# Reordering the per-tick stage lists of the tensor, scalar and vector engines in the layer-1 attention phase

A Trainium2 kernel in raw Bass, reviewed for correctness before it was run.

## The reference

~~~python
import numpy as np
import jax
import jax.numpy as jnp
def _softmax(x, axis=-1):
    return jax.nn.softmax(x, axis=axis)
def _gelu(x):
    return jax.nn.gelu(x, approximate=True)
def _silu(x):
    return jax.nn.silu(x)
def _sigmoid(x):
    return jax.nn.sigmoid(x)
def _layernorm(x, axis=-1, eps=1e-05):
    m = jnp.mean(x, axis=axis, keepdims=True)
    v = jnp.var(x, axis=axis, keepdims=True)
    return (x - m) / jnp.sqrt(v + eps)
def _scatter_add(tgt, idx, src, axis=0):
    return tgt.at[idx].add(src)
def _segment_sum(src, seg, n):
    return jax.ops.segment_sum(src, seg, n)
kernel_name = 'mk_xattn_ffn_d2_seqx_r8_440429'
def setup_inputs(seed: int=0):
    np.random.seed(seed)
    _w = jnp.asarray
    def _rec_inputs():
        import jax
        import jax.numpy as jnp
        _rk = jax.random.key(seed)
        x = -0.000125 + 0.9999 * jax.random.normal(jax.random.fold_in(_rk, 1), (32, 64, 512), jnp.float32)
        _lenS = 64 - jax.random.randint(jax.random.fold_in(_rk, 7), (32,), 0, max(1, 64 // 4) + 1, jnp.int32)
        _lenS2 = 64 - jax.random.randint(jax.random.fold_in(_rk, 8), (32,), 0, max(1, 64 // 4) + 1, jnp.int32)
        _ctx_4096P = jax.random.normal(jax.random.fold_in(_rk, 11), (32, 16, 512), jnp.float32)
        _ctx_4096c = jax.random.dirichlet(jax.random.fold_in(_rk, 511), 0.3 * jnp.ones((16,), jnp.float32), (32, 64))
        _ctx_4096t = jnp.einsum('bsk,bkd->bsd', _ctx_4096c, _ctx_4096P)
        _ctx_4096t = _ctx_4096t * jax.lax.rsqrt(jnp.mean(jnp.square(_ctx_4096t)) + 1e-12) * 0.953939
        ctx_4096 = -1.52775e-05 + 0.999936 * (_ctx_4096t + 0.3 * jax.random.normal(jax.random.fold_in(_rk, 611), (32, 64, 512), jnp.float32))
        return (x, ctx_4096)
    x, ctx_4096 = _rec_inputs()
    def _L0_xattn_setup():
        import jax, jax.numpy as jnp
        import numpy as np
        NUM_HEADS = 8
        def _proj(W, b, x):
            return jnp.einsum('oi,bil->bol', W, x) + b[:, None]
        key = jax.random.key(seed)
        ks = jax.random.split(key, 11)
        B, D, L = (16, 64, 512)
        s = 1.0 / np.sqrt(D).astype(np.float32)
        return {'x_query': jax.random.normal(ks[0], (B, D, L), jnp.float32), 'x_key': jax.random.normal(ks[1], (B, D, L), jnp.float32), 'x_value': jax.random.normal(ks[2], (B, D, L), jnp.float32), 'Wq': jax.random.normal(ks[3], (D, D), jnp.float32) * s, 'bq': jax.random.normal(ks[4], (D,), jnp.float32) * 0.01, 'Wk': jax.random.normal(ks[5], (D, D), jnp.float32) * s, 'bk': jax.random.normal(ks[6], (D,), jnp.float32) * 0.01, 'Wv': jax.random.normal(ks[7], (D, D), jnp.float32) * s, 'bv': jax.random.normal(ks[8], (D,), jnp.float32) * 0.01, 'Wo': jax.random.normal(ks[9], (D, D), jnp.float32) * s, 'bo': jax.random.normal(ks[10], (D,), jnp.float32) * 0.01}
    _L0_xattn_all = _L0_xattn_setup()
    _L0_xattn_in = {k: v for k, v in _L0_xattn_all.items() if k in ('Wq', 'bq', 'Wk', 'bk', 'Wv', 'bv', 'Wo', 'bo')}
    del _L0_xattn_all
    def _L0_ffn_setup():
        import jax, jax.numpy as jnp
        import numpy as np
        TOP_K = 2
        key = jax.random.key(seed)
        k0, k1, k2 = jax.random.split(key, 3)
        B, S, D, H, E = (4, 256, 512, 512, 8)
        sc = 1.0 / np.sqrt(D).astype(np.float32)
        x = jax.random.normal(k0, (B, S, D), dtype=jnp.float32)
        W_gate = jax.random.normal(k1, (D, E), dtype=jnp.float32) * sc
        b_gate = jnp.zeros((E,), dtype=jnp.float32)
        W_e = jax.random.normal(k2, (E, D, H), dtype=jnp.float32) * sc
        b_e = jnp.zeros((E, H), dtype=jnp.float32)
        return {'x': x, 'W_gate': W_gate, 'b_gate': b_gate, 'W_e': W_e, 'b_e': b_e}
    _L0_ffn_all = _L0_ffn_setup()
    _L0_ffn_in = {k: v for k, v in _L0_ffn_all.items() if k in ('W_gate', 'b_gate', 'W_e', 'b_e')}
    del _L0_ffn_all
    def _L1_xattn_setup():
        import jax, jax.numpy as jnp
        import numpy as np
        EMBED = 512
        HEADS = 32
        GROUP = 4
        KV_HEADS = HEADS // GROUP
        HEAD_DIM = EMBED // HEADS
        B, S = (2, 256)
        key = jax.random.key(seed)
        ks = jax.random.split(key, 7)
        scale = 0.02
        return {'queries': jax.random.normal(ks[0], (B, S, EMBED), dtype=jnp.float32), 'keys': jax.random.normal(ks[1], (B, S, EMBED), dtype=jnp.float32), 'values': jax.random.normal(ks[2], (B, S, EMBED), dtype=jnp.float32), 'Wq': jax.random.normal(ks[3], (EMBED, EMBED), dtype=jnp.float32) * scale, 'Wk': jax.random.normal(ks[4], (EMBED, KV_HEADS * HEAD_DIM), dtype=jnp.float32) * scale, 'Wv': jax.random.normal(ks[5], (EMBED, KV_HEADS * HEAD_DIM), dtype=jnp.float32) * scale, 'Wo': jax.random.normal(ks[6], (EMBED, EMBED), dtype=jnp.float32) * scale}
    _L1_xattn_all = _L1_xattn_setup()
    _L1_xattn_in = {k: v for k, v in _L1_xattn_all.items() if k in ('Wq', 'Wk', 'Wv', 'Wo')}
    del _L1_xattn_all
    def _L1_ffn_setup():
        import jax, jax.numpy as jnp
        import numpy as np
        HIDDEN = 512
        INTER = 1376
        BATCH, SEQ = (2, 256)
        key = jax.random.key(seed)
        ks = jax.random.split(key, 7)
        s_h = 1.0 / np.sqrt(HIDDEN)
        s_i = 1.0 / np.sqrt(INTER)
        return {'hidden_states': jax.random.normal(ks[0], (BATCH, SEQ, HIDDEN), dtype=jnp.float32), 'w_gate': jax.random.uniform(ks[1], (INTER, HIDDEN), jnp.float32, -s_h, s_h), 'b_gate': jax.random.uniform(ks[2], (INTER,), jnp.float32, -s_h, s_h), 'w_up': jax.random.uniform(ks[3], (INTER, HIDDEN), jnp.float32, -s_h, s_h), 'b_up': jax.random.uniform(ks[4], (INTER,), jnp.float32, -s_h, s_h), 'w_down': jax.random.uniform(ks[5], (HIDDEN, INTER), jnp.float32, -s_i, s_i), 'b_down': jax.random.uniform(ks[6], (HIDDEN,), jnp.float32, -s_i, s_i)}
    _L1_ffn_all = _L1_ffn_setup()
    _L1_ffn_in = {k: v for k, v in _L1_ffn_all.items() if k in ('w_gate', 'b_gate', 'w_up', 'b_up', 'w_down', 'b_down')}
    del _L1_ffn_all
    return {'x': x, 'ctx_4096': ctx_4096, 'L0_xattn_Wq': _L0_xattn_in['Wq'], 'L0_xattn_bq': _L0_xattn_in['bq'], 'L0_xattn_Wk': _L0_xattn_in['Wk'], 'L0_xattn_bk': _L0_xattn_in['bk'], 'L0_xattn_Wv': _L0_xattn_in['Wv'], 'L0_xattn_bv': _L0_xattn_in['bv'], 'L0_xattn_Wo': _L0_xattn_in['Wo'], 'L0_xattn_bo': _L0_xattn_in['bo'], 'L0_ffn_W_gate': _L0_ffn_in['W_gate'], 'L0_ffn_b_gate': _L0_ffn_in['b_gate'], 'L0_ffn_W_e': _L0_ffn_in['W_e'], 'L0_ffn_b_e': _L0_ffn_in['b_e'], 'L1_xattn_Wq': _L1_xattn_in['Wq'], 'L1_xattn_Wk': _L1_xattn_in['Wk'], 'L1_xattn_Wv': _L1_xattn_in['Wv'], 'L1_xattn_Wo': _L1_xattn_in['Wo'], 'L1_ffn_w_gate': _L1_ffn_in['w_gate'], 'L1_ffn_b_gate': _L1_ffn_in['b_gate'], 'L1_ffn_w_up': _L1_ffn_in['w_up'], 'L1_ffn_b_up': _L1_ffn_in['b_up'], 'L1_ffn_w_down': _L1_ffn_in['w_down'], 'L1_ffn_b_down': _L1_ffn_in['b_down']}
def reference(x, ctx_4096, L0_xattn_Wq, L0_xattn_bq, L0_xattn_Wk, L0_xattn_bk, L0_xattn_Wv, L0_xattn_bv, L0_xattn_Wo, L0_xattn_bo, L0_ffn_W_gate, L0_ffn_b_gate, L0_ffn_W_e, L0_ffn_b_e, L1_xattn_Wq, L1_xattn_Wk, L1_xattn_Wv, L1_xattn_Wo, L1_ffn_w_gate, L1_ffn_b_gate, L1_ffn_w_up, L1_ffn_b_up, L1_ffn_w_down, L1_ffn_b_down):
    import jax
    import jax.numpy as jnp
    def _L0_xattn_ref(x_query, x_key, x_value, Wq, bq, Wk, bk, Wv, bv, Wo, bo):
        import jax, jax.numpy as jnp
        import numpy as np
        NUM_HEADS = 8
        def _proj(W, b, x):
            return jnp.einsum('oi,bil->bol', W, x) + b[:, None]
        B, D, L = x_query.shape
        h = NUM_HEADS
        Lh = L // h
        q = _proj(Wq, bq, x_query)
        k = _proj(Wk, bk, x_key)
        v = _proj(Wv, bv, x_value)
        qh = q.reshape(B, D, h, Lh).transpose(2, 0, 1, 3)
        kh = k.reshape(B, D, h, Lh).transpose(2, 0, 1, 3)
        vh = v.reshape(B, D, h, Lh).transpose(2, 0, 1, 3)
        scale = 1.0 / jnp.sqrt(jnp.asarray(Lh, x_query.dtype))
        scores = jnp.einsum('hbdk,hbek->hbde', qh, kh) * scale
        p = jax.nn.softmax(scores, axis=-1)
        xh = jnp.einsum('hbde,hbek->hbdk', p, vh)
        x = xh.transpose(1, 2, 0, 3).reshape(B, D, L)
        return _proj(Wo, bo, x)
    def _L0_ffn_ref(x, W_gate, b_gate, W_e, b_e):
        import jax, jax.numpy as jnp
        import numpy as np
        TOP_K = 2
        logits = x @ W_gate + b_gate
        _, top_idx = jax.lax.top_k(logits, TOP_K)
        y_all = jax.nn.relu(jnp.einsum('bsd,edh->bseh', x, W_e) + b_e)
        y = jnp.take_along_axis(y_all, top_idx[..., None], axis=2)
        return y.mean(axis=2)
    def _L1_xattn_ref(queries, keys, values, Wq, Wk, Wv, Wo):
        import jax, jax.numpy as jnp
        import numpy as np
        EMBED = 512
        HEADS = 32
        GROUP = 4
        KV_HEADS = HEADS // GROUP
        HEAD_DIM = EMBED // HEADS
        B, S = (2, 256)
        b, s, _ = queries.shape
        q = (queries @ Wq).reshape(b, s, KV_HEADS, GROUP, HEAD_DIM)
        k = (keys @ Wk).reshape(b, s, KV_HEADS, HEAD_DIM)
        v = (values @ Wv).reshape(b, s, KV_HEADS, HEAD_DIM)
        scale = 1.0 / jnp.sqrt(jnp.asarray(HEAD_DIM, dtype=q.dtype))
        scores = jnp.einsum('bqhgd,bkhd->bhgqk', q, k) * scale
        attn = jax.nn.softmax(scores, axis=-1)
        out = jnp.einsum('bhgqk,bkhd->bqhgd', attn, v)
        out = out.reshape(b, s, EMBED)
        return out @ Wo
    def _L1_ffn_ref(hidden_states, w_gate, b_gate, w_up, b_up, w_down, b_down):
        import jax, jax.numpy as jnp
        import numpy as np
        HIDDEN = 512
        INTER = 1376
        BATCH, SEQ = (2, 256)
        gate = jax.nn.silu(jnp.einsum('bsh,ih->bsi', hidden_states, w_gate) + b_gate)
        up = jnp.einsum('bsh,ih->bsi', hidden_states, w_up) + b_up
        return jnp.einsum('bsi,hi->bsh', gate * up, w_down) + b_down
    x = x + _L0_xattn_ref(_layernorm(x, axis=-1), ctx_4096, ctx_4096, L0_xattn_Wq, L0_xattn_bq, L0_xattn_Wk, L0_xattn_bk, L0_xattn_Wv, L0_xattn_bv, L0_xattn_Wo, L0_xattn_bo)
    x = x + _L0_ffn_ref(_layernorm(x, axis=-1), L0_ffn_W_gate, L0_ffn_b_gate, L0_ffn_W_e, L0_ffn_b_e)
    x = x + _L1_xattn_ref(_layernorm(x, axis=-1), ctx_4096, ctx_4096, L1_xattn_Wq, L1_xattn_Wk, L1_xattn_Wv, L1_xattn_Wo)
    x = x + _L1_ffn_ref(_layernorm(x, axis=-1), L1_ffn_w_gate, L1_ffn_b_gate, L1_ffn_w_up, L1_ffn_b_up, L1_ffn_w_down, L1_ffn_b_down)
    return x
_drawn_inputs = setup_inputs
def setup_inputs(seed=0):
    import zlib
    import numpy as np
    out = dict(_drawn_inputs(seed))
    spreads = {'L0_ffn_b_gate': (0.0, 0.1), 'L0_ffn_b_e': (0.0, 0.1)}
    factors = {'L0_xattn_bq': 4.033,
     'L0_xattn_bk': 2.949,
     'L0_xattn_bv': 4.588,
     'L0_xattn_bo': 6.045,
     'L1_xattn_Wq': 8.0,
     'L1_xattn_Wk': 8.0,
     'L1_ffn_b_gate': 8.0,
     'L1_ffn_b_up': 8.0,
     'L1_ffn_b_down': 4.284}
    for name, (base, spread) in spreads.items():
        noise = np.random.default_rng([zlib.crc32(name.encode()), seed]).standard_normal(out[name].shape)
        drawn = base * np.exp(spread * noise) if base else spread * noise
        out[name] = jnp.asarray(drawn.astype(out[name].dtype))
    for name, factor in factors.items():
        out[name] = (out[name] * factor).astype(out[name].dtype)
    return out
~~~

## The kernel before

This version passed the check below.

Parts that the change does not touch are left out, as marked.

~~~python
import concourse.bass as bass
from concourse import mybir
from contextlib import ExitStack
F32 = mybir.dt.float32
F32R = mybir.dt.float32r
BF16 = mybir.dt.bfloat16
I32 = mybir.dt.int32
U32 = mybir.dt.uint32
ALU = mybir.AluOpType
ACT = mybir.ActivationFunctionType
AX = mybir.AxisListType
P = 128
BATCH, SEQ, DIM = 32, 64, 512
TILES = BATCH * SEQ // P
KD = DIM // P
EPS = 1e-5
H0 = 8
LH = DIM // H0
SCALE0 = LH ** -0.5
EXPERTS = 8
EW = KD * DIM
REGION = BATCH * SEQ + P
BLOCKS = 2 * TILES + EXPERTS - 1
KVH, GROUP, HD = 8, 4, 16
SCALE1 = HD ** -0.5
INTER = 1376
NI = -(-INTER // P)
TG = 4
# ... lines 29 to 38 left out
def upto(t, tiles):
    return min(t, tiles) if isinstance(t, int) else t
def pipelined(eng, tiles, stages):
    last_lag = max(lag for _, lag in stages)
    first = last_lag + 2 + last_lag % 2
# ... lines 44 to 56 left out
class Ctx:
# ... lines 58 to 60 left out
    def sb(self, name, shape, dt=F32):
        return self.stack.enter_context(self.nc.sbuf_tensor(self.prefix + name, shape, dt))
    def pb(self, name):
        return self.stack.enter_context(self.nc.psum_tensor(self.prefix + name, [P, 512], F32))
    def sem(self, name):
        self.sems.append(self.stack.enter_context(self.nc.semaphore(self.prefix + name)))
# ... lines 67 to 79 left out
def layer0_phase(nc, shared, a):
    with ExitStack() as stack:
# ... lines 82 to 116 left out
        po = stack.enter_context(nc.psum_tensor("a_po", [P, 2, 512], F32))
        N_CONST = 13
# ... lines 119 to 143 left out
        def _(sp):
# ... lines 145 to 171 left out
            def store_x1(t, p):
                after(sp, (x1_ready, t + 1), tick=sp_tick)
                sp.dma_start(shared["x1"][t, :, :], x_res[:, p, :]).then_inc(x1_stored[p], 16)
            pipelined(sp, TILES, [(load_residual, 3), (load_x, 0), (load_ctx, 0), (load_weights, 1), (store_x1, 4)])
            sp.wait_ge(pad_ready, 1)
            for e in range(EXPERTS):
# ... lines 178 to 183 left out
        def _(pool):
# ... lines 185 to 222 left out
            def scatter(t, p):
                after(pool, (at_ready, t + 1), tick=pool_tick)
                for k in range(2):
                    pool.indirect_dma_start(out=shared["xs"], out_offset=bass.IndirectOffsetOnAxis(ap=ati[:, p, k:k + 1], axis=0),
                                            in_=xn2[:, p, :], in_offset=None).then_inc(scattered[p], 16)
            pipelined(pool, TILES, [(scatter, 5), (scale_x, 0), (scale_x1, 3), (low_part, 2)])
            for i in range(2):
                pool.wait_ge(scattered[i], 16 * TILES)
        @block.scalar
        def _(act):
# ... lines 233 to 240 left out
            def norm_x1(t, p):
                after(act, (rs2_ready, t + 1), (xt_made, t - 1), (scattered[p], 2 * slot_full(t, p) - 32), tick=act_tick)
                act.activation(xn2[:, p, :], x_res[:, p, :], ACT.Identity, scale=rstd2[:, p, 0:1], bias=rstd2[:, p, 1:2]).then_inc(xn2_ready, 1)
            def exponent(t, p):
                after(act, (s_shifted, t + 1), tick=act_tick)
                act.activation(score[:, p, :], score[:, p, :], ACT.Exp, scale=SCALE0).then_inc(exp_done, 1)
            def keep_probT(t, p):
                after(act, (pt_made, t + 1), (o_made, t - 1), tick=act_tick)
                act.activation(probT[:, p, :], pt[:, :], ACT.Copy).then_inc(pt_kept, 1)
# ... lines 250 to 252 left out
            def high_part(t, p):
                after(act, (w_loaded[p], slot_full(t, p)), tick=act_tick)
                act.activation(shared["w_hi"][:, bass.ds(1024 * t, 1024)], wstage[:, p, :], ACT.Copy).then_inc(w_hi, 1)
            pipelined(act, TILES, [(keep_xT, 4), (keep_probT, 2), (keep_v, 1), (norm_x, 0), (norm_x1, 3), (exponent, 1), (high_part, 1)])
        @block.tensor
        def _(pe):
# ... lines 259 to 265 left out
            def make_v(t, p):
                after(pe, (v_kept, t), tick=pe_tick)
                pe.matmul(pv[:, :], wv[:, :], ctx_in[:, p, :], start=True, stop=True).then_inc(v_made, 1)
            def make_q(t, p):
                after(pe, (xn_ready, t + 1), (k_kept, t + 1), tick=pe_tick)
                for j in range(4):
# ... lines 272 to 286 left out
            def make_attn(t, p):
# ... lines 288 to 293 left out
                mm.then_inc(o_made, 1)
            def project(t, p):
                after(pe, (o_kept, t + 1), (x1_ready, t), tick=pe_tick)
                pe.matmul(py[:, :], wo[:, :], attn[:, p, :], start=True, stop=True).then_inc(y_made, 1)
# ... lines 298 to 307 left out
            def make_rank(t, p):
                after(pe, (both_ready, t + 1), (place_step, 5 * t - 2), tick=pe_tick)
                pe.matmul(pr[:, 0:8], before[:, :], both[:, p, :], start=True, stop=False)
                pe.matmul(pr[:, 0:8], ones[:, :], seenb[:, :], start=False, stop=True).then_inc(r_made, 1)
            pipelined(pe, TILES, [(make_q, 1), (transpose_x, 4), (make_rank, 5), (project, 3), (transpose_probs, 2), (make_logits, 4), (make_v, 1), (make_scores, 1), (make_attn, 2), (make_k, 0)])
            pe.wait_ge(at_ready, TILES)
            pe.matmul(pr[:, 0:8], ones[:, :], seenb[:, :], start=True, stop=True).then_inc(count_made, 1)
        @block.vector
        def _(dve):
# ... lines 317 to 332 left out
            bk4, bq4 = (b[:, :, :].rearrange("p (x a) o -> p x (a o)", x=1).to_broadcast([P, 4, P]) for b in (bk, bq))
            def max_scores(t, p):
                after(dve, (s_made, t + 1), tick=dve_tick)
                dve.tensor_reduce(smax[:, p, :], ps[:, :].rearrange("p (g e) -> p g e", g=8), AX.X, ALU.max).then_inc(max_step, 1)
            def shift_scores(t, p):
                after(dve, (pt_made, t - 1), (max_step, t + 1), tick=dve_tick)
                peak = smax[:, p, :].rearrange("p (g x) -> p g x", x=1).to_broadcast([P, 8, 64])
                dve.tensor_tensor(score[:, p, :].rearrange("p (g e) -> p g e", g=8), ps[:, :].rearrange("p (g e) -> p g e", g=8), peak, ALU.subtract).then_inc(s_shifted, 1)
            def heads():
                return po[:, :, 0:260].rearrange("p b (h l) -> p b h l", h=4)
            def invert_sums(t, p):
                after(dve, (o_made, t + 1), tick=dve_tick)
                dve.reciprocal(rsum[:, p, :, :], heads()[:, :, :, 64:65]).then_inc(sum_step, 1)
            def keep_attn(t, p):
                after(dve, (y_made, t - 1), (sum_step, t + 1), tick=dve_tick)
                dve.tensor_tensor(attn[:, p, :].rearrange("p (b h l) -> p b h l", b=2, h=4), heads()[:, :, :, 0:64],
# ... lines 349 to 385 left out
            def round_ranks(t, p):
                after(dve, (place_step, 5 * t + 5), (scattered[p], 2 * slot_full(t, p) - 32), tick=dve_tick)
                dve.tensor_copy(ati[:, p, :], at_kept[:, t, :]).then_inc(at_ready, 1)
            pipelined(dve, TILES, [(keep_q, 1), (add_region, 5), (pick_ranks, 5), (add_residual, 3), (sum_ranks, 5), (sum_x, 0), (round_ranks, 5), (sum_x1, 3), (average_x, 0), (average_x1, 3), (add_gate_bias, 4), (max_scores, 1), (sort_logits, 4), (shift_scores, 1), (find_experts, 4), (invert_sums, 2), (keep_attn, 2), (mark_experts, 4), (keep_k, 0), (add_marks, 4)])
            steps = [0]
            def then(ins):
# ... lines 392 to 428 left out
def expert_phase(nc, shared, b_e):
    with ExitStack() as stack:
# ... lines 431 to 446 left out
        def _(sp):
# ... lines 448 to 453 left out
            def store(b, p):
                after(sp, (result_made, b + 1), tick=sp_tick)
                sp.dma_start(y_v[b, :, :], result[:, p, :]).then_inc(stored[p], 16)
            pipelined(sp, BLOCKS, [(load, 0), (store, 3)])
            for i in range(2):
                sp.wait_ge(stored[i], 16 * ((BLOCKS + 1 - i) // 2))
# ... lines 460 to 463 left out
        def _(pe):
# ... lines 465 to 470 left out
            def multiply(b, p):
# ... lines 472 to 479 left out
                mm.then_inc(y_made, 1)
            pipelined(pe, BLOCKS, [(transpose_rows, 0), (multiply, 1)])
        @block.scalar
        def _(act):
# ... lines 484 to 486 left out
            def rectify(b, p):
                after(act, (biased_made, b + 1), (stored[p], slot_full(b, p) - 16), tick=act_tick)
                act.activation(result[:, p, :], biased[:, p, :], ACT.Relu, scale=0.5).then_inc(result_made, 1)
            pipelined(act, BLOCKS, [(keep_high, 0), (rectify, 1)])
        @block.vector
        def _(dve):
# ... lines 493 to 496 left out
            def add_bias(b, p):
                at = dve.value_load(table[0:1, 1, bass.ds(b, 1)], min_val=0, max_val=(EXPERTS - 1) * DIM)
                after(dve, (y_made, b + 1), (result_made, b - 1), tick=dve_tick)
                dve.tensor_tensor(biased[:, p, :], py[p][:, :], bias[:, bass.ds(at, DIM)], ALU.add).then_inc(biased_made, 1)
            pipelined(dve, BLOCKS, [(keep_low, 0), (add_bias, 1)])
GUC = 2 * KD * INTER // TILES
def layer1_phase(nc, shared, a):
    with ExitStack() as stack:
# ... lines 505 to 533 left out
        N_CONST = 6
# ... lines 535 to 539 left out
        def _(sp):
# ... lines 541 to 568 left out
            def store_norm(t, p):
                after(sp, (n_ready, t + 1), tick=sp_tick)
                sp.dma_start(shared["n3"][t, :, :], n_out[:, p, :]).then_inc(n_stored[p], 16)
            pipelined(sp, TILES, [(load_ctx, 1), (load_gate_up, 1), (store_x2, 2), (store_x3, 5), (store_norm, 5), (load_x2, 3), (load_x1, 0)])
            for i in range(2):
                sp.wait_ge(n_stored[i], 8 * TILES)
                sp.wait_ge(x3_stored[i], 8 * TILES)
        @block.gpsimd
        def _(pool):
# ... lines 578 to 590 left out
            pool.wait_ge(zeroed, 4)
            pool.affine_select(out=own_head[:, :], in_=own_head[:, :], compare_op=ALU.is_ge, fill=0.0,
                               base=HD - 1, pattern=[[HD, KVH]], channel_multiplier=-1).then_inc(const_made, 1)
            pool.wait_ge(const_made, N_CONST)
            def gather(t, p):
                after(pool, (x2_ready, t - 1), (y_loaded[p], 2 * slot_full(t, p) - 32), tick=pool_tick)
                pool.tensor_copy(y_at[:, p, :], shared["y_at"][:, bass.ds(2 * t, 2)]).then_inc(yat_ready, 1)
                after(pool, (yat_ready, t + 1), tick=pool_tick)
                for k in range(2):
                    pool.indirect_dma_start(out=y_in[:, p, k, :], out_offset=None, in_=shared["ys"],
                                            in_offset=bass.IndirectOffsetOnAxis(ap=y_at[:, p, k:k + 1], axis=0)).then_inc(y_loaded[p], 16)
            def add_first(t, p):
                after(pool, (x1_loaded[p], slot_full(t, p)), (y_loaded[p], 2 * slot_full(t, p)), tick=pool_tick)
                pool.tensor_tensor(x_in[:, p, :], x_in[:, p, :], y_in[:, p, 0, :], ALU.add).then_inc(x2_added, 1)
            def inverse_deviation(t, m, r, step, done):
                pool.tensor_scalar(m[:, 1:2], m[:, 1:2], EPS, None, ALU.add).then_inc(step, 1)
                after(pool, (step, 2 * t + 1), tick=pool_tick)
                pool.tensor_tensor(r[:, 0:1], m[:, 1:2], minus_half[:, :], ALU.pow).then_inc(step, 1)
                after(pool, (step, 2 * t + 2), tick=pool_tick)
                pool.tensor_scalar(r[:, 1:2], m[:, 0:1], -1.0, r[:, 0:1], ALU.mult, ALU.mult).then_inc(done, 1)
            def scale_x2(t, p):
                after(pool, (mv_ready, t + 1), (xn_ready, t - 1), tick=pool_tick)
                inverse_deviation(t, mv[:, p, :], rstd[:, p, :], rs_step, rs_ready)
            def scale_x3(t, p):
                after(pool, (mv3_ready, t + 1), (n_ready, t - 1), tick=pool_tick)
                inverse_deviation(t, mv3[:, p, :], rstd3[:, p, :], rs3_step, rs3_ready)
            def spread_keys(t, p):
                after(pool, (kt_kept, t + 1), (s_made, 4 * t - 4), tick=pool_tick)
                for b in range(2):
                    pool.tensor_tensor(keys[:, p, b, :].rearrange("p (h e) -> p h e", h=KVH),
                                       kT[:, p, 64 * b:64 * b + 64].rearrange("p (x e) -> p x e", x=1).to_broadcast([P, KVH, 64]),
                                       own_head[:, :].rearrange("p (h x) -> p h x", x=1).to_broadcast([P, KVH, 64]), ALU.mult).then_inc(keys_ready, 1)
            def low_part(t, p):
                after(pool, (gu_hi, t + 1), tick=pool_tick)
                dst = bass.ds(GUC * t, GUC)
                pool.tensor_tensor(shared["gu_lo"][:, dst], stage[:, p, 0:GUC], shared["gu_hi"][:, dst].bitcast(F32), ALU.subtract).then_inc(gu_lo, 1)
            pipelined(pool, TILES, [(add_first, 1), (scale_x2, 1), (scale_x3, 4), (gather, 0), (low_part, 2), (spread_keys, 2)])
        @block.scalar
        def _(act):
            for n in range(4):
                act.wait_ge(proj_loaded[n], 16)
                act.activation(proj_hi[:, n // 2, 1024 * (n % 2):1024 * (n % 2) + 1024], stage[:, n % 2, :], ACT.Copy).then_inc(proj_hi_made, 1)
            def keep_kT(t, p):
                after(act, (kv_made, t + 1), (keys_ready, 2 * t - 2), tick=act_tick)
                act.activation(kT[:, p, :], pg[:, 0:P], ACT.Copy).then_inc(kt_kept, 1)
            def norm_x(t, p):
                after(act, (rs_ready, t + 1), (xt_made, t - 1), tick=act_tick)
                act.activation(xn[:, p, :], x_in[:, p, :], ACT.Identity, scale=rstd[:, p, 0:1], bias=rstd[:, p, 1:2]).then_inc(xn_ready, 1)
            def norm_x3(t, p):
                after(act, (rs3_ready, t + 1), (n_stored[p], slot_full(t, p) - 16), tick=act_tick)
                act.activation(n_out[:, p, :], x_out[:, p, :], ACT.Identity, scale=rstd3[:, p, 0:1], bias=rstd3[:, p, 1:2]).then_inc(n_ready, 1)
            def keep_high_x(t, p):
                after(act, (xt_made, t + 1), (q_made, t - 1), tick=act_tick)
                act.activation(xT_hi[:, p, :], pg[:, :], ACT.Copy).then_inc(xhi_kept, 1)
            def keep_q_rows(t, p):
                after(act, (q_made, t + 1), (qt_made, t - 1), tick=act_tick)
                act.activation(q_rows[:, p, :], ph[:, :], ACT.Copy).then_inc(q_rows_kept, 1)
            def keep_q(t, p):
                after(act, (qt_made, t + 1), (s_made, 4 * t - 4), tick=act_tick)
                act.activation(qT[:, p, :].rearrange("p (b g q) -> p g b q", b=2, g=GROUP),
                               ph[:, :].rearrange("p (g b q) -> p g b q", g=GROUP, b=2), ACT.Copy).then_inc(q_kept, 1)
            def exponent(i):
                def stage_(t, p):
                    after(act, (s_shifted, 4 * t + i + 1), tick=act_tick)
                    act.activation(score[:, i % 2, :], score[:, i % 2, :], ACT.Exp, scale=SCALE1).then_inc(exp_done, 1)
                return stage_
            def keep_probT(i):
                def stage_(t, p):
                    after(act, (pt_made, 4 * t + i + 1), (o_made, 4 * t + i - 1), tick=act_tick)
                    act.activation(probT[:, i % 2, :], pt[i % 2][:, :], ACT.Copy).then_inc(pt_kept, 1)
                return stage_
            def keep_high_attn(t, p):
                after(act, (at_made, t + 1), (w_made, t - 1), tick=act_tick)
                act.activation(aT_hi[:, p, :].rearrange("p (g b q) -> p b g q", g=GROUP, b=2),
                               pg[:, :].rearrange("p (b g q) -> p b g q", b=2, g=GROUP), ACT.Copy).then_inc(ahi_kept, 1)
            def high_part(t, p):
                after(act, (gu_loaded[p], slot_full(t, p)), tick=act_tick)
                act.activation(shared["gu_hi"][:, bass.ds(GUC * t, GUC)], stage[:, p, 0:GUC], ACT.Copy).then_inc(gu_hi, 1)
            pipelined(act, TILES, [(keep_high_attn, 4), (exponent(0), 3), (exponent(1), 3), (keep_probT(0), 3), (exponent(2), 3),
                                   (keep_probT(1), 3), (keep_high_x, 2), (exponent(3), 3), (keep_probT(2), 3), (keep_kT, 2), (norm_x3, 4),
                                   (keep_probT(3), 3), (norm_x, 1), (keep_q_rows, 2), (high_part, 1), (keep_q, 2)])
        @block.tensor
        def _(pe):
            pe.wait_ge(const_made, N_CONST)
            pe.wait_ge(weights_loaded, 32)
            pe.wait_ge(proj_lo_made, 4)
            def transpose_x(t, p):
                after(pe, (xn_ready, t + 1), (ahi_kept, t - 1), (alo_kept, t - 1), tick=pe_tick)
                for k in range(KD):
                    mm = pe.transpose(pg[:, P * k:P * k + P], xn[:, p, P * k:P * k + P], ident[:, :])
                mm.then_inc(xt_made, 1)
            def make_q(t, p):
                after(pe, (xhi_kept, t + 1), (xlo_kept, t + 1), (x3_ready, t - 1), tick=pe_tick)
                for k in range(KD):
                    hi, lo = xT_hi[:, p, P * k:P * k + P], xT_lo[:, p, P * k:P * k + P]
                    cols = slice(DIM * k, DIM * k + DIM)
                    pe.matmul(ph[:, :], hi, proj_hi[:, 0, cols], start=k == 0, stop=False)
                    pe.matmul(ph[:, :], hi, proj_lo[:, 0, cols], start=False, stop=False)
                    mm = pe.matmul(ph[:, :], lo, proj_hi[:, 0, cols], start=False, stop=k == KD - 1)
                mm.then_inc(q_made, 1)
            def transpose_q(t, p):
                after(pe, (q_rows_kept, t + 1), tick=pe_tick)
                for g in range(GROUP):
                    mm = pe.transpose(ph[:, P * g:P * g + P], q_rows[:, p, P * g:P * g + P], ident[:, :])
                mm.then_inc(qt_made, 1)
            def make_kv(t, p):
                after(pe, (ctx_loaded[p], slot_full(t, p)), (xhi_kept, t + 1), (xlo_kept, t + 1), tick=pe_tick)
                rows = ctxT[:, p, :].rearrange("p (k n) -> p k n", k=KD)
                for k in range(KD):
                    pe.matmul(pg[:, 0:P], wk[:, k, :], rows[:, k, :], start=k == 0, stop=k == KD - 1)
                for k in range(KD):
                    mm = pe.matmul(pg[:, P:2 * P], rows[:, k, :], wv[:, k, :], start=k == 0, stop=k == KD - 1)
                mm.then_inc(kv_made, 1)
            def scores(i):
                def stage_(t, p):
                    after(pe, (q_kept, t + 1), (keys_ready, 2 * t + 2), (s_shifted, 4 * t + i - 1), tick=pe_tick)
                    pe.matmul(ps[i % 2][:, :], qT[:, p, P * i:P * i + P], keys[:, p, i // 2, :], start=True, stop=True).then_inc(s_made, 1)
                return stage_
            def transpose_probs(i):
                def stage_(t, p):
                    after(pe, (exp_done, 4 * t + i + 1), (pt_kept, 4 * t + i - 1), tick=pe_tick)
                    for j in range(4):
                        mm = pe.transpose(pt[i % 2][:, P * j:P * j + P], score[:, i % 2, P * j:P * j + P], ident[:, :])
                    mm.then_inc(pt_made, 1)
                return stage_
            def attend(i):
                def stage_(t, p):
                    b = i // 2
                    after(pe, (pt_kept, 4 * t + i + 1), (o_kept, 2 * t + b - 1), tick=pe_tick)
                    for j in range(4):
                        at = 136 * (i % 2) + 34 * j
                        mm = pe.matmul(po[b][:, at:at + 34], probT[:, i % 2, P * j:P * j + P],
                                       values[:, p, b, j, :, :].rearrange("p r d -> p (r d)"), start=True, stop=True)
                    mm.then_inc(o_made, 1)
                return stage_
            def transpose_attn(t, p):
                after(pe, (o_kept, 2 * t + 2), (kt_kept, upto(t + 2, TILES)), (v_kept, 4 * upto(t + 2, TILES)), tick=pe_tick)
                for i in range(4):
                    mm = pe.transpose(pg[:, P * i:P * i + P], attn[:, p, P * i:P * i + P], ident[:, :])
                mm.then_inc(at_made, 1)
            def project(t, p):
                after(pe, (ahi_kept, t + 1), (alo_kept, t + 1), (q_kept, upto(t + 2, TILES)), tick=pe_tick)
                for g in range(GROUP):
                    hi, lo = aT_hi[:, p, P * g:P * g + P], aT_lo[:, p, P * g:P * g + P]
                    cols = slice(DIM * g, DIM * g + DIM)
                    pe.matmul(ph[:, :], hi, proj_hi[:, 1, cols], start=g == 0, stop=False)
                    pe.matmul(ph[:, :], hi, proj_lo[:, 1, cols], start=False, stop=False)
                    mm = pe.matmul(ph[:, :], lo, proj_hi[:, 1, cols], start=False, stop=g == GROUP - 1)
                mm.then_inc(w_made, 1)
            pipelined(pe, TILES, [(transpose_attn, 4), (scores(0), 3), (scores(1), 3), (project, 4), (transpose_probs(0), 3), (scores(2), 3),
                                  (transpose_probs(1), 3), (transpose_x, 2), (scores(3), 3), (attend(0), 3), (transpose_probs(2), 3),
                                  (make_kv, 2), (attend(1), 3), (transpose_probs(3), 3), (make_q, 2), (attend(2), 3), (attend(3), 3),
                                  (transpose_q, 2)])
        @block.vector
        def _(dve):
            dve.wait_ge(const_made, N_CONST)
            for n in range(4):
                dve.wait_ge(proj_hi_made, n + 1)
                cols = slice(1024 * (n % 2), 1024 * (n % 2) + 1024)
                dve.tensor_tensor(proj_lo[:, n // 2, cols], stage[:, n % 2, :], proj_hi[:, n // 2, cols].bitcast(F32), ALU.subtract).then_inc(proj_lo_made, 1)
            def add_second(t, p):
                after(dve, (x2_added, t + 1), tick=dve_tick)
                dve.tensor_tensor(x_in[:, p, :], x_in[:, p, :], y_in[:, p, 1, :], ALU.add).then_inc(x2_ready, 1)
            def sum_x2(t, p):
                after(dve, (x2_ready, t + 1), tick=dve_tick)
                dve.bn_stats(stats[:, p, :], x_in[:, p, :]).then_inc(stat_step, 1)
            def average_x2(t, p):
                after(dve, (stat_step, t + 1), (rs_ready, t - 1), tick=dve_tick)
                dve.bn_aggr(mv[:, p, :], stats[:, p, :]).then_inc(mv_ready, 1)
            def keep_low_x(t, p):
                after(dve, (xhi_kept, t + 1), (q_made, t - 1), tick=dve_tick)
                dve.tensor_tensor(xT_lo[:, p, :], pg[:, :], xT_hi[:, p, :].bitcast(F32), ALU.subtract).then_inc(xlo_kept, 1)
            def keep_values(t, p):
                after(dve, (kt_kept, t + 1), (o_made, 4 * t - 4), tick=dve_tick)
                for r in range(2):
                    for b in range(2):
                        made = pg[64 * b:64 * b + 64, P:2 * P].rearrange("p (j r d) -> p j r d", j=4, r=2)
                        dve.tensor_copy(values[64 * r:64 * r + 64, p, b, :, r, 0:HD], made[:, :, r, :]).then_inc(v_kept, 1)
            def score_rows(i):
                return ps[i % 2][:, :].rearrange("p (h e) -> p h e", h=KVH)
            def max_scores(i):
                def stage_(t, p):
                    after(dve, (s_made, 4 * t + i + 1), tick=dve_tick)
                    dve.tensor_reduce(smax[:, i % 2, :], score_rows(i), AX.X, ALU.max).then_inc(max_step, 1)
                return stage_
            def shift_scores(i):
                def stage_(t, p):
                    after(dve, (max_step, 4 * t + i + 1), (pt_made, 4 * t + i - 1), tick=dve_tick)
                    peak = smax[:, i % 2, :].rearrange("p (h x) -> p h x", x=1).to_broadcast([P, KVH, 64])
                    dve.tensor_tensor(score[:, i % 2, :].rearrange("p (h e) -> p h e", h=KVH), score_rows(i), peak, ALU.subtract).then_inc(s_shifted, 1)
                return stage_
            def heads(b):
                return po[b][:, 0:272].rearrange("p (c h d) -> p c h d", c=2, h=KVH)
            def invert_sums(b):
                def stage_(t, p):
                    after(dve, (o_made, 4 * t + 2 * b + 2), tick=dve_tick)
                    dve.reciprocal(rsum[:, b, :, :, :], heads(b)[:, :, :, HD:HD + 1]).then_inc(sum_step, 1)
                return stage_
            def keep_attn(b):
                def stage_(t, p):
                    after(dve, (sum_step, 2 * t + b + 1), (at_made, t - 1), tick=dve_tick)
                    dve.tensor_tensor(attn[:, p, 256 * b:256 * b + 256].rearrange("p (c h d) -> p c h d", c=2, h=KVH), heads(b)[:, :, :, 0:HD],
                                      rsum[:, b, :, :, :].to_broadcast([P, 2, KVH, HD]), ALU.mult).then_inc(o_kept, 1)
                return stage_
            def keep_low_attn(t, p):
                after(dve, (ahi_kept, t + 1), (w_made, t - 1), tick=dve_tick)
                order = "p (g b q) -> p b g q"
                dve.tensor_tensor(aT_lo[:, p, :].rearrange(order, g=GROUP, b=2), pg[:, :].rearrange("p (b g q) -> p b g q", b=2, g=GROUP),
                                  aT_hi[:, p, :].bitcast(F32).rearrange(order, g=GROUP, b=2), ALU.subtract).then_inc(alo_kept, 1)
            def add_attn(t, p):
                after(dve, (w_made, t + 1), (x2_loaded[p], slot_full(t, p)), tick=dve_tick)
                dve.tensor_tensor(x_out[:, p, :], ph[:, :], x_out[:, p, :], ALU.add).then_inc(x3_ready, 1)
            def sum_x3(t, p):
                after(dve, (x3_ready, t + 1), tick=dve_tick)
                dve.bn_stats(stats3[:, p, :], x_out[:, p, :]).then_inc(stat3_step, 1)
            def average_x3(t, p):
                after(dve, (stat3_step, t + 1), (rs3_ready, t - 1), tick=dve_tick)
                dve.bn_aggr(mv3[:, p, :], stats3[:, p, :]).then_inc(mv3_ready, 1)
            pipelined(dve, TILES, [(max_scores(0), 3), (keep_low_attn, 4), (shift_scores(0), 3), (max_scores(1), 3), (add_second, 1),
                                   (shift_scores(1), 3), (sum_x2, 1), (add_attn, 4), (average_x2, 1), (max_scores(2), 3), (sum_x3, 4),
                                   (shift_scores(2), 3), (average_x3, 4), (keep_low_x, 2), (max_scores(3), 3), (shift_scores(3), 3),
                                   (keep_values, 2), (invert_sums(0), 3), (keep_attn(0), 3), (invert_sums(1), 3), (keep_attn(1), 3)])
def ffn_phase(nc, shared, a, out):
    TOK, GROUPS, LAST = TG * P, TILES // TG, NI - 1
    with ExitStack() as stack:
        c = Ctx(nc, stack, "d_")
        sb, pb, sem = c.sb, c.pb, c.sem
        down_hi, down_lo = sb("down_hi", [P, NI, DIM], F32R), sb("down_lo", [P, NI, DIM], F32R)
        ident = sb("ident", [P, P])
        b_gate, b_up, minus_gate, b_down = sb("b_gate", [P, NI]), sb("b_up", [P, NI]), sb("minus_gate", [P, NI]), sb("b_down", [P, DIM])
        stage, n_in, x_res = sb("stage", [P, 2, DIM]), sb("n_in", [P, TG, DIM]), sb("x_res", [P, TG, DIM])
        nT_hi, nT_lo = sb("nT_hi", [P, KD, TOK], F32R), sb("nT_lo", [P, KD, TOK], F32R)
        expo, hid = sb("expo", [P, 2, TOK]), sb("hid", [P, 2, TOK])
        hid_hi, hid_lo = sb("hid_hi", [P, 2, TOK], F32R), sb("hid_lo", [P, 2, TOK], F32R)
        pgate, pup = [pb(f"pgate{i}") for i in range(2)], [pb(f"pup{i}") for i in range(2)]
        pdown = [pb(f"pdown{i}") for i in range(TG)]
        tbank = (pgate[1], pup[1])
        names = ("zeroed ident_made bias_loaded minus_made down_hi_made down_lo_made t_made nhi_kept nlo_kept gate_made up_made "
                 "expo_made expo_step gated hid_made hi_made lo_made down_done res_biased y_ready")
        (zeroed, ident_made, bias_loaded, minus_made, down_hi_made, down_lo_made, t_made, nhi_kept, nlo_kept, gate_made, up_made,
         expo_made, expo_step, gated, hid_made, hi_made, lo_made, down_done, res_biased, y_ready) = (sem(n) for n in names.split())
        n_loaded, res_loaded, stored = ([sem(f"{n}{i}") for i in range(TG)] for n in ("n_loaded", "res_loaded", "stored"))
        down_loaded = [sem(f"down_loaded{i}") for i in range(2)]
        sp_tick, act_tick, pool_tick, pe_tick, dve_tick = (sem(e + "_tick") for e in ("sp", "act", "pool", "pe", "dve"))
        stack.callback(c.clear)
        block = stack.enter_context(nc.Block())
        out_v = out.rearrange("(t b) s d -> t (b s) d", b=2)
        gu_hi, gu_lo = shared["gu_hi"], shared["gu_lo"]
        def width(i):
            return min(P, INTER - P * i)
        def read_before(g, i):
            return NI * g + i - (1 if i else 0)
        @block.sync
        def _(sp):
            def load(g):
                for n in range(TG):
                    after(sp, (t_made, TG * (g - 1) + n + 1), tick=sp_tick)
                    sp.dma_start(n_in[:, n, :], shared["n3"][TG * g + n, :, :]).then_inc(n_loaded[n], 16)
            def load_residual(g):
                for n in range(TG):
                    after(sp, (stored[n], 16 * g), tick=sp_tick)
                    sp.dma_start(x_res[:, n, :], shared["x3"][TG * g + n, :, :]).then_inc(res_loaded[n], 16)
            load(0)
            for buf, b in ((b_gate, "b_gate"), (b_up, "b_up")):
                sp.dma_start(buf[:, 0:LAST], a[b + "_main"]).then_inc(bias_loaded, 16)
                sp.dma_start(buf[0:width(LAST), LAST:NI], a[b + "_rest"]).then_inc(bias_loaded, 16)
            sp.dma_start(b_down[:, :], a["b_down"].partition_broadcast(P)).then_inc(bias_loaded, 16)
            for i in range(NI):
                if i >= 2:
                    sp.wait_ge(down_lo_made, i - 1)
                sp.dma_start(stage[0:width(i), i % 2, :], a["w_down"][P * i:P * i + width(i), :]).then_inc(down_loaded[i % 2], 16)
            load_residual(0)
            with sp.Fori(1, GROUPS) as g:
                load(g)
                load_residual(g)
        @block.gpsimd
        def _(pool):
            identity(pool, ident, zeroed, ident_made)
            pool.wait_ge(bias_loaded, 80)
            pool.tensor_scalar(minus_gate[:, 0:LAST], b_gate[:, 0:LAST], -1.0, None, ALU.mult).then_inc(minus_made, 1)
            pool.wait_ge(minus_made, 1)
            pool.tensor_scalar(minus_gate[0:width(LAST), LAST:NI], b_gate[0:width(LAST), LAST:NI], -1.0, None, ALU.mult).then_inc(minus_made, 1)
            for i in range(NI):
                pool.wait_ge(down_hi_made, i + 1)
                w = width(i)
                pool.tensor_tensor(down_lo[0:w, i, :], stage[0:w, i % 2, :], down_hi[0:w, i, :].bitcast(F32), ALU.subtract).then_inc(down_lo_made, 1)
            def group(g):
                for n in range(TG):
                    after(pool, (res_loaded[n], 16 * g + 16), tick=pool_tick)
                    pool.tensor_tensor(x_res[:, n, :], x_res[:, n, :], b_down[:, :], ALU.add).then_inc(res_biased, 1)
                for n in range(TG):
                    after(pool, (y_ready, TG * g + n + 1), tick=pool_tick)
                    pool.dma_start(out_v[TG * g + n, :, :], x_res[:, n, :]).then_inc(stored[n], 16)
            pool.wait_ge(minus_made, 2)
            with pool.Fori(0, GROUPS) as g:
                group(g)
            for n in range(TG):
                pool.wait_ge(stored[n], 16 * GROUPS)
        @block.scalar
        def _(act):
            act.wait_ge(minus_made, 2)
            def keep_high_n(g, n):
                after(act, (t_made, TG * g + n + 1), tick=act_tick)
                act.activation(nT_hi[:, :, P * n:P * n + P], tbank[n % 2][:, :].rearrange("p (k n) -> p k n", k=KD), ACT.Copy).then_inc(nhi_kept, 1)
            def exponent(g, i):
                w = width(i)
                after(act, (gate_made, NI * g + i + 1), (gated, read_before(g, i)), tick=act_tick)
# ... lines 898 to 902 left out
            def group(g):
# ... lines 904 to 909 left out
                for i in range(NI):
                    if isinstance(g, int):
                        w = width(i)
                        act.wait_ge(down_loaded[i % 2], 16 * (i // 2 + 1))
                        act.activation(down_hi[0:w, i, :], stage[0:w, i % 2, :], ACT.Copy).then_inc(down_hi_made, 1)
                    exponent(g, i)
                    if i:
                        keep_high(g, i - 1)
# ... lines 918 to 1013 left out
def build(nc, a, out, phases=4):
    with ExitStack() as stack:
        def sb(name, shape, dt=F32):
            return stack.enter_context(nc.sbuf_tensor(name, shape, dt))
        def dram(name, shape):
            return nc.dram_tensor(name, shape, F32, kind="Internal").ap()
# ... lines 1020 to 1026 left out
        with ExitStack() as moe:
            shared["w_hi"] = moe.enter_context(nc.sbuf_tensor("expert_w_hi", [P, EXPERTS * EW], F32R))
            shared["w_lo"] = moe.enter_context(nc.sbuf_tensor("expert_w_lo", [P, EXPERTS * EW], F32R))
# ... lines 1030 to 1046 left out
TRANSPOSED = ("L0_xattn_Wq", "L0_xattn_Wk", "L0_xattn_Wv", "L0_xattn_Wo", "L1_ffn_w_gate", "L1_ffn_w_up", "L1_ffn_w_down")
# ... lines 1048 to 1061 left out
def kernel(**inputs):
# ... lines 1063 to 1067 left out
    args = {n: nc.dram_tensor(n, x.shape, mybir.dt.from_np(x.dtype), kind="ExternalInput").ap() for n, x in arrays.items()}
    out = nc.dram_tensor("out", (BATCH, SEQ, DIM), F32, kind="ExternalOutput").ap()
# ... lines 1070 to 1073 left out
~~~

## The change

The change reschedules the layer-1 grouped-query attention pipeline so that the normalised input of a later tile is transposed and split into high and low parts earlier in each tick. `transpose_x`, `keep_high_x` and `keep_low_x` move ahead of most of the softmax work. `make_kv`, `keep_kT` and `transpose_q` also move up a little, and `scores(0)` now opens the tensor engine's tick. Stage bodies, lags and semaphore waits stay the same; only the order within a tick changes, to shorten stalls between engines.

~~~diff
--- before.py
+++ after.py
@@ -665,10 +665,10 @@
                                pg[:, :].rearrange("p (b g q) -> p b g q", b=2, g=GROUP), ACT.Copy).then_inc(ahi_kept, 1)
             def high_part(t, p):
                 after(act, (gu_loaded[p], slot_full(t, p)), tick=act_tick)
                 act.activation(shared["gu_hi"][:, bass.ds(GUC * t, GUC)], stage[:, p, 0:GUC], ACT.Copy).then_inc(gu_hi, 1)
-            pipelined(act, TILES, [(keep_high_attn, 4), (exponent(0), 3), (exponent(1), 3), (keep_probT(0), 3), (exponent(2), 3),
-                                   (keep_probT(1), 3), (keep_high_x, 2), (exponent(3), 3), (keep_probT(2), 3), (keep_kT, 2), (norm_x3, 4),
+            pipelined(act, TILES, [(keep_high_attn, 4), (exponent(0), 3), (exponent(1), 3), (keep_high_x, 2), (keep_probT(0), 3),
+                                   (exponent(2), 3), (keep_probT(1), 3), (exponent(3), 3), (keep_kT, 2), (keep_probT(2), 3), (norm_x3, 4),
                                    (keep_probT(3), 3), (norm_x, 1), (keep_q_rows, 2), (high_part, 1), (keep_q, 2)])
         @block.tensor
         def _(pe):
             pe.wait_ge(const_made, N_CONST)
@@ -736,12 +736,11 @@
                     pe.matmul(ph[:, :], hi, proj_hi[:, 1, cols], start=g == 0, stop=False)
                     pe.matmul(ph[:, :], hi, proj_lo[:, 1, cols], start=False, stop=False)
                     mm = pe.matmul(ph[:, :], lo, proj_hi[:, 1, cols], start=False, stop=g == GROUP - 1)
                 mm.then_inc(w_made, 1)
-            pipelined(pe, TILES, [(transpose_attn, 4), (scores(0), 3), (scores(1), 3), (project, 4), (transpose_probs(0), 3), (scores(2), 3),
-                                  (transpose_probs(1), 3), (transpose_x, 2), (scores(3), 3), (attend(0), 3), (transpose_probs(2), 3),
-                                  (make_kv, 2), (attend(1), 3), (transpose_probs(3), 3), (make_q, 2), (attend(2), 3), (attend(3), 3),
-                                  (transpose_q, 2)])
+            pipelined(pe, TILES, [(scores(0), 3), (transpose_attn, 4), (scores(1), 3), (transpose_x, 2), (project, 4), (transpose_probs(0), 3),
+                                  (scores(2), 3), (transpose_probs(1), 3), (scores(3), 3), (attend(0), 3), (make_kv, 2), (transpose_probs(2), 3),
+                                  (attend(1), 3), (transpose_probs(3), 3), (make_q, 2), (attend(2), 3), (transpose_q, 2), (attend(3), 3)])
         @block.vector
         def _(dve):
             dve.wait_ge(const_made, N_CONST)
             for n in range(4):
@@ -806,11 +805,11 @@
             def average_x3(t, p):
                 after(dve, (stat3_step, t + 1), (rs3_ready, t - 1), tick=dve_tick)
                 dve.bn_aggr(mv3[:, p, :], stats3[:, p, :]).then_inc(mv3_ready, 1)
             pipelined(dve, TILES, [(max_scores(0), 3), (keep_low_attn, 4), (shift_scores(0), 3), (max_scores(1), 3), (add_second, 1),
-                                   (shift_scores(1), 3), (sum_x2, 1), (add_attn, 4), (average_x2, 1), (max_scores(2), 3), (sum_x3, 4),
-                                   (shift_scores(2), 3), (average_x3, 4), (keep_low_x, 2), (max_scores(3), 3), (shift_scores(3), 3),
-                                   (keep_values, 2), (invert_sums(0), 3), (keep_attn(0), 3), (invert_sums(1), 3), (keep_attn(1), 3)])
+                                   (shift_scores(1), 3), (keep_low_x, 2), (sum_x2, 1), (add_attn, 4), (average_x2, 1), (max_scores(2), 3),
+                                   (sum_x3, 4), (shift_scores(2), 3), (average_x3, 4), (max_scores(3), 3), (shift_scores(3), 3), (keep_values, 2),
+                                   (invert_sums(0), 3), (keep_attn(0), 3), (invert_sums(1), 3), (keep_attn(1), 3)])
 def ffn_phase(nc, shared, a, out):
     TOK, GROUPS, LAST = TG * P, TILES // TG, NI - 1
     with ExitStack() as stack:
         c = Ctx(nc, stack, "d_")
~~~

## The check

The check is the build for the chip, then a run in the instruction-level simulator with its race detector on. The run must end, and the outputs must be finite and agree with the reference within bounds. The ways it can end:

A. it passes
B. a data race: two accesses to the same memory (SBUF, PSUM or DRAM) that nothing orders, a PSUM bank conflict among them
C. a semaphore race: a wait that different increments can meet, or an increment or clear that is not ordered with a wait and can change what the wait sees
D. deadlock or hang: instructions wait on each other for ever, whether the build finds the cycle, the simulator stops, or the run times out
E. NaN or inf turns up in an output or on the way
F. wrong values: finite, but they differ from the reference by more than the check allows
G. a read of memory that was never written or still holds another tile's data, or an access out of bounds
H. the build refuses the kernel: no space, an operand or instruction that the hardware rules do not allow, or a check of the builder such as low-precision accumulation
I. the chip stops the program with an error

## The review, before the run

Only three `pipelined` lists change. The risk is an ordering that came from program order rather than from an `after` line. Let k be the tick; a stage of lag L handles tile k-L.

**Deadlock, steady state.**
- Tensor engine: `scores(0)` needs `q_kept` and `keys_ready` from tick k-1. `transpose_attn(k-4)` needs `o_kept`, `kt_kept` and `v_kept` from tick k-1.
- `transpose_x(k-2)` needs `ahi_kept` and `alo_kept` of tile k-4. These come from the first scalar stage and the second vector stage. The vector stage before it, `max_scores(0)`, needs only `scores(0)`, now issued first.
- `keep_high_x` follows `exponent(1)`, which needs `shift_scores(1)`; that precedes `keep_low_x` on the vector engine.
- `keep_kT` needs `make_kv`, which follows `attend(0)`; that needs `keep_probT(0)`, earlier on the scalar engine.
- `transpose_q` before `attend(3)` needs `keep_q_rows`, whose predecessors need nothing after `transpose_probs(3)` on the tensor engine and nothing after `shift_scores(3)` on the vector engine. No cycle found.

**ps, pt, po, score.** Each reuse carries its own wait: `(s_shifted, 4 * t + i - 1)`, `(pt_kept, 4 * t + i - 1)`, `(o_kept, 2 * t + b - 1)`, `(pt_made, 4 * t + i - 1)`. Indices 0 to 3 keep their order on every engine, so the counts match.

**ph.** `project` waits for `q_kept` and `make_q` for `x3_ready`. In the drain, `project(15)` follows `transpose_attn(15)`, whose `o_kept` 32 comes after `add_attn(14)` in vector order. Safe.

**xT_hi, xT_lo, xn, kT, values.** Their reuse waits (`q_made`, `xt_made`, `keys_ready`, `o_made`) hold in the new order. First-tile `values` reads are still ordered through the `shift_scores` chain.

**pg, steady state.** `transpose_x(t)` overwrites all four column blocks. The previous tick's last readers are `keep_kT(t-1)` and `keep_values(t-1)`. `transpose_x` does not wait for them itself: `after(pe, (xn_ready, t + 1), (ahi_kept, t - 1), (alo_kept, t - 1), tick=pe_tick)`. They are covered by `transpose_attn(t-2)`, earlier in the same tick, which waits for `(v_kept, 4 * upto(t + 2, TILES))`. From tick 4 on this holds: `transpose_attn(0)` waits for `v_kept` 8.

**pg, tick 3.** Here t is 1 for `transpose_x`, and `transpose_attn(-1)` does not exist. The `ahi_kept` and `alo_kept` thresholds are 0, leaving only `xn_ready` 2.
- In the old list `transpose_x(1)` followed `transpose_probs(0)` and `transpose_probs(1)` of tile 0. Those wait for `exp_done`, hence `s_shifted`, hence vector instructions of tick 3, which follow `keep_values(0)` of tick 2 in vector order. That chain protected the bank.
- In the new list only `scores(0)` and `scores(1)` of tile 0 precede it. Their `s_shifted` thresholds are -1 and 0. `keys_ready` 2 comes from `spread_keys(0)`, which waits for `kt_kept` 1. That covers `keep_kT(0)` but not `keep_values(0)`, which starts from the same `kt_kept`.
- `q_kept` 1 comes through `transpose_q(0)` and `keep_q(0)`, independent of `keep_values(0)`.
- `xn_ready` 2 goes back through `scale_x2(1)` to `average_x2(1)`. That precedes `keep_values(0)` in the vector list, so it proves nothing.

So `made = pg[64 * b:64 * b + 64, P:2 * P]` is read by four vector copies while nothing forbids the tensor engine from writing `pg[:, P * k:P * k + P]` with k = 1. The Trainium skill's PSUM page says concurrent access by two engines to one bank and quadrant is a collision even at disjoint columns. By timing the copies probably finish while GpSimd spreads the keys, so values may be right, but no semaphore establishes it. A detector that follows orderings should report it.

**Others.** Shapes, dtypes, allocation and arithmetic are untouched, and accumulation groups in pg and ph stay contiguous. No semaphore gains an incrementing engine.

Least trusted: `transpose_x(1)` against `keep_values(0)` at tick 3.

A 12%, B 80%, C 2%, D 3%, E 0.5%, F 1%, G 0.5%, H 0.5%, I 0.5%.
Forecast: B

## The result

The version failed with a data race.

~~~text
PsumBankConflict: PSUM bank conflict (core 0): PE WRITE(c_pg) and the earlier DVE READ(c_pg) both use PSUM bank 6, partitions 0-31, and nothing orders them: the earlier instruction is DVE instruction #468 and engine PE is only synchronized with DVE instructions through #465. Two engines may not access one 2048-byte PSUM bank within the same 32-partition quadrant at the same time, reads included and whether or not their bytes overlap (here partitions 0-63 on DVE and 0-127 on PE): the bank is one single-ported RAM per partition and the hardware does not arbitrate. On trn2 the NEFF runs to completion and NRT reports TRAINIUM_NC_ERROR_TYPE_PSUM_COLLISION (NRT_EXEC_COMPLETED_WITH_ERR, code 1004), a colliding read can return corrupted data and a colliding Activation or DVE write is mostly dropped; measured for every pairing of a PE write, an Activation read or write and a DVE read or write in one block, clean across quadrants and across banks. Order the two with a semaphore wait, or put them on different banks. (neuron-cc's scheduler fences such pairs, in a pass concourse does not run; Tile serializes the accesses to each PSUM bank.)
Prior Instruction I-5631 : DVE TensorCopy out=[dt.float32@c_values_set+34833:[[544, 64], [34, 4], [1, 16]]] in=[dt.float32@c_pg_set+144:[[512, 64], [32, 4], [1, 16]]]  update:S[c_v_kept]++1
Current Instruction I-4564 :  PE Matmult wait:S[c_xn_ready]>=2 out=[dt.float32@c_pg_set:[[512, 128], [1, 128]]] in=[dt.float32@c_ident_set:[[128, 128], [1, 128]], dt.float32@c_xn_set+512:[[1024, 128], [1, 128]]] start_tensor_calc=True stop_tensor_calc=True is_transpose=True tile_size=(128, 128) tile_position=(0, 0) 
~~~

## The repair

A later version passed the same check. Against the failing version:

~~~diff
--- before.py
+++ after.py
@@ -669,19 +669,19 @@
             pipelined(act, TILES, [(keep_high_attn, 4), (exponent(0), 3), (exponent(1), 3), (keep_high_x, 2), (keep_probT(0), 3),
                                    (exponent(2), 3), (keep_probT(1), 3), (exponent(3), 3), (keep_kT, 2), (keep_probT(2), 3), (norm_x3, 4),
                                    (keep_probT(3), 3), (norm_x, 1), (keep_q_rows, 2), (high_part, 1), (keep_q, 2)])
         @block.tensor
         def _(pe):
             pe.wait_ge(const_made, N_CONST)
             pe.wait_ge(weights_loaded, 32)
             pe.wait_ge(proj_lo_made, 4)
             def transpose_x(t, p):
-                after(pe, (xn_ready, t + 1), (ahi_kept, t - 1), (alo_kept, t - 1), tick=pe_tick)
+                after(pe, (ahi_kept, t - 1), (alo_kept, t - 1), (kt_kept, t), (v_kept, 4 * t), (xn_ready, t + 1), tick=pe_tick)
                 for k in range(KD):
                     mm = pe.transpose(pg[:, P * k:P * k + P], xn[:, p, P * k:P * k + P], ident[:, :])
                 mm.then_inc(xt_made, 1)
             def make_q(t, p):
                 after(pe, (xhi_kept, t + 1), (xlo_kept, t + 1), (x3_ready, t - 1), tick=pe_tick)
                 for k in range(KD):
                     hi, lo = xT_hi[:, p, P * k:P * k + P], xT_lo[:, p, P * k:P * k + P]
                     cols = slice(DIM * k, DIM * k + DIM)
                     pe.matmul(ph[:, :], hi, proj_hi[:, 0, cols], start=k == 0, stop=False)
~~~

## Why

The fault lies in the new tensor-engine list, which places `(transpose_x, 2)` before `(transpose_probs(0), 3)` and `(transpose_probs(1), 3)`. `transpose_x` writes the whole of `pg`. `keep_values` still reads `pg[64 * b:64 * b + 64, P:2 * P]` of the previous tile. The only wait lines in the failing `transpose_x` are `after(pe, (xn_ready, t + 1), (ahi_kept, t - 1), (alo_kept, t - 1), tick=pe_tick)`, and none of them names `v_kept`.

The message fixes the trip.
- The Matmult waits for `S[c_xn_ready]>=2`, so t + 1 = 2 and t = 1. Its operand `c_xn_set+512` is slot p = 1. Its output `c_pg_set` at offset 0 is the k = 0 transpose.
- The copy reads `c_pg_set+144`, which is column P + 16, so r = 1. It reads 64 partitions from 0, so b = 0. Its output offset is 34833 = 64·544 + 17, which is r = 1, b = 0, slot 0. `keep_values(2)` needs `make_kv(2)`, which the tensor engine issues after `transpose_x(1)`, so slot 0 here means tile 0.

For t = 1 the two `t - 1` thresholds are 0, so only `xn_ready` 2 binds. It leads back through `norm_x(1)` and `scale_x2(1)` to `average_x2(1)`. On the vector engine in that tick, `average_x2(1)` is the stage directly before `keep_values(0)`. If waits are not numbered, #465 is `average_x2(1)` and #466 to #469 are the four copies. Then #468 is the third copy, r = 1, b = 0, as its operands say.

The two tensor stages that run first in tick 3, `scores(0)` and `scores(1)` of tile 0, add nothing. Their `keys_ready` 2 proves `kt_kept` 1 but not `keep_values(0)`, and their `s_shifted` thresholds are -1 and 0.

In the old list, `transpose_probs(0)` of tile 0 came before `transpose_x(1)`. It waits for `exp_done` 1, hence for `s_shifted` 1, hence for a vector instruction issued after `keep_values(0)`. That chain protected the bank without being written as a wait on it. From tick 4 on, `transpose_attn` waits for `(v_kept, 4 * upto(t + 2, TILES))` ahead of `transpose_x`, so only `transpose_x(1)` was exposed.

The reported pair touches different columns, 0 to 127 against 144 upward, and conflicts because the bank is shared. The next transpose, k = 1, would write the very columns being read.

The repair changes one line. `(v_kept, 4 * t)` is the cure: at t = 1 it waits for 4, all four copies of tile 0. It is a real ordering of the write after the reads, so it does more than quiet the check. `(kt_kept, t)` protects the other reader, `keep_kT`. It is already implied, since `keep_values` waits for `(kt_kept, t + 1)` before each copy group. Leaving it out was not run. Moving `(xn_ready, t + 1)` to the end changes no condition.

The repaired version keeps all three reordered lists and passes, so with that wait added the new order neither deadlocked nor gave wrong values in the check.

Not settled: whether the copies and the transpose overlapped in simulated time, and whether the tensor-engine reorder alone, without the scalar and vector ones, would give the same report (not run). By the chain above the pair would still be unordered. The body of `after` and most of `pipelined` are left out, so which wait is carried by the instruction is seen only in the message.

## On a chip

Yes, if the copies of tile 0 are still running when `transpose_x(1)` starts: the Trainium skill's page "PSUM — Partial Sum Buffer" says that a tensor-engine write and a vector read of one bank and quadrant raise `PSUM_COLLISION`, end with status 1004 and can give the reader wrong data. The code adds a second harm, since the k = 1 transpose overwrites the value columns being copied. No chip run is shown, so whether the two meet in time there is open.

## The review in hindsight

The review was right, with the exact pair and tile. The deciding step was to leave the steady state, where `transpose_attn(t-2)` covers the bank, and work tick 3 with numbers: "`transpose_attn(-1)` does not exist" and the `t - 1` thresholds are 0. It then traced `xn_ready` 2 back to `average_x2(1)` and saw that this stage stands before `keep_values(0)` in the vector list. The tool's "only synchronized with DVE instructions through #465" agrees with that.

It also said where the old protection came from, the `transpose_probs` chain of the same tick, which is what made the reorder the cause. It named the k = 1 overlap, while the tool stopped one transpose earlier, at k = 0, on the bank rule. The review had cited that rule too, for disjoint columns. Its remark that the copies "probably finish" in time was marked as resting on timing and remains untested. Its finding of no deadlock is borne out by the repaired version, which keeps the new order and passes.

## What to carry to other kernels

When stages are reordered in a software pipeline, list for every shared buffer which wait orders its reuse, and treat protection that comes only from an earlier stage in the list as something the move can remove. Check the first ticks separately: a stage that covers the bank in the steady state may not have started, and thresholds such as `t - 1` are then 0 or less. For PSUM, count every access by another engine to the bank in the same quadrant, whichever columns it touches, and check that a wait in the overwriting stage, or one that its engine has passed before it, covers each.
